# A change to a kernel

A Trainium2 kernel in raw Bass. Each change is traced through the code before it is run; then its result is given, and at the end why.

## The inputs

The reference program's inputs, by name, type and shape:

~~~text
x: float32 [3125, 128]
src: int32 [103125]
dst: int32 [103125]
edge_attr_10: float32 [103125, 10]
edge_attr_4: float32 [103125, 4]
edge_weight: float32 [103125]
node_vec1: float32 [3125, 1]
L0_gnn_W_neigh1: float32 [128, 128]
L0_gnn_b_neigh1: float32 [128]
L0_gnn_W_self1: float32 [128, 128]
L0_gnn_b_self1: float32 [128]
L0_gnn_W_neigh2: float32 [128, 128]
L0_gnn_b_neigh2: float32 [128]
L0_gnn_W_self2: float32 [128, 128]
L0_gnn_b_self2: float32 [128]
L1_gnn_W1: float32 [128, 128]
L1_gnn_b1: float32 [128]
L1_gnn_W2: float32 [128, 64]
L1_gnn_b2: float32 [64]
L1_gnn_W3: float32 [64, 128]
L1_gnn_b3: float32 [128]
L1_gnn_W4: float32 [128, 128]
L1_gnn_b4: float32 [128]
L2_gnn_W_fc1: float32 [10, 100]
L2_gnn_W_fc2: float32 [100, 128]
L2_gnn_W_sc0: float32 [32, 32]
L2_gnn_W_sc1: float32 [32, 32]
L2_gnn_W_l1_0: float32 [32, 32]
L2_gnn_W_l1_1: float32 [32, 32]
L2_gnn_W_l2_0: float32 [64, 32]
L2_gnn_W_l2_1: float32 [64, 32]
L2_gnn_W_alpha: float32 [64, 1]
L3_gnn_ip_w1: float32 [128, 256]
L3_gnn_ip_b1: float32 [256]
L3_gnn_ip_ln_w: float32 [256]
L3_gnn_ip_ln_b: float32 [256]
L3_gnn_ip_w2: float32 [256, 128]
L3_gnn_ip_b2: float32 [128]
L3_gnn_pn_w: float32 [128]
L3_gnn_pn_b: float32 [128]
L3_gnn_ta_w1: float32 [1, 128]
L3_gnn_ta_b1: float32 [128]
L3_gnn_ta_ln_w: float32 [128]
L3_gnn_ta_ln_b: float32 [128]
L3_gnn_ta_w2: float32 [128, 128]
L3_gnn_ta_b2: float32 [128]
L3_gnn_g1_w: float32 [128, 128]
L3_gnn_g1_att_src: float32 [4, 32]
L3_gnn_g1_att_dst: float32 [4, 32]
L3_gnn_g1_ew: float32 [128, 128]
L3_gnn_g1_att_edge: float32 [4, 32]
L3_gnn_g1_b: float32 [128]
L3_gnn_g2_w: float32 [128, 128]
L3_gnn_g2_att_src: float32 [4, 32]
L3_gnn_g2_att_dst: float32 [4, 32]
L3_gnn_g2_ew: float32 [128, 128]
L3_gnn_g2_att_edge: float32 [4, 32]
L3_gnn_g2_b: float32 [128]
L3_gnn_n1_w: float32 [128]
L3_gnn_n1_b: float32 [128]
L3_gnn_n2_w: float32 [128]
L3_gnn_n2_b: float32 [128]
~~~

## The kernel

This version passes the check below. Parts that the changes do not touch are left out, as marked.

~~~python
from contextlib import ExitStack
import numpy as np
import concourse.bass as bass
from concourse import mybir
F32 = mybir.dt.float32
I32 = mybir.dt.int32
BF16 = mybir.dt.bfloat16
F16 = mybir.dt.float16
F8 = mybir.dt.float8e4
U8 = mybir.dt.uint8
ALU = mybir.AluOpType
ACT = mybir.ActivationFunctionType
AX = mybir.AxisListType.X
P = 128
N = 3125
E = 103125
D = 128
MUL = 32
HEADS = 4
C = D // HEADS
BUCKETS = -(-N // P)
NP = BUCKETS * P
TILES = -(-E // P)
EP = TILES * P
RUN = TILES
ITEMS = TILES + BUCKETS - 1
RING = 16
TURNS = -(-ITEMS // RING)
ITEMS_RUN = TURNS * RING
IBLK = -(-ITEMS_RUN // P)
IPAD = IBLK * P
ZR = 13
# ... lines 33 to 41 stand in the diff
CHUNKS = [(c, min(c + 512, NP)) for c in range(0, NP, 512)]
SLOT = 3232
MID = NP // 2
GROUP = 4
QUADS = RING // GROUP
# ... lines 47 to 67 left out
def gnn_kernel(nc, io, out):
    with ExitStack() as ctx:
        def sb(name, shape, dt=F32):
            return ctx.enter_context(nc.sbuf_tensor(name, shape, dt))
        sems = {}
        def S(name):
            if name not in sems:
                sems[name] = ctx.enter_context(nc.semaphore(name))
            return sems[name]
        def dram(name, shape, dt=F32):
            return nc.dram_tensor(name, shape, dt).ap()
        ps = ctx.enter_context(nc.psum_tensor("ps", [P, 8 * 512], F32))
# ... lines 80 to 93 left out
        mem = sb("mem", [P, 7 * SLOT + 20 * RUN])
        big = mem[:, 0:7 * SLOT]
        G = [big[:, i * SLOT:i * SLOT + NP] for i in range(7)]
        edge = mem[:, 7 * SLOT:7 * SLOT + 20 * RUN]
        fillw = edge[:, 0:8 * RUN]
# ... lines 99 to 101 left out
        srcI = sb("srcI", [P, IPAD], I32)
        src_scan = sb("src_scan", [P, RUN], I32)
        keep = sb("keep", [P, RUN])
        still = sb("still", [P, RUN])
        bk_row = sb("bk_row", [1, ITEMS_RUN], I32)
        quad_row = sb("quad_row", [1, ITEMS_RUN // GROUP], I32)
# ... lines 108 to 114 stand in the diff
        nodeid, cnt, rowptr, nextptr, deg, invdeg, has, dinv = (nd(i) for i in range(8))
        a8, aeloop8 = nd(8, 8), nd(16, 8)
        nodei = sb("nodei", [P, 3 * BUCKETS], I32)
# ... lines 118 to 120 left out
        am = gat[:, 16 * BUCKETS:24 * BUCKETS]
# ... lines 122 to 132 left out
        carry_in = sb("carry_in", [P, 8])
        rp_d = dram("rp_d", [NP + P])
# ... lines 135 to 146 stand in the diff
            return a.rearrange("p (a b) -> p a b", b=k)
        deg_bc, xT, attr_bc = G[0], G[1], G[5]
        tile_row = G[2][0:1, 0:IPAD].bitcast(I32)
# ... lines 150 to 173 left out
        ae_ring = G[2][:, IPAD + 4 * TW_COLS:IPAD + 4 * TW_COLS + RING * 8]
        taln_kept, taln = G[5][:, CSPLIT:CSPLIT + D], G[3][:, 4 * TW_COLS:4 * TW_COLS + D]
        tw1_ps, tw2_ps = ps[:, 2 * 512:3 * 512], ps[:, 3 * 512:4 * 512]
# ... lines 177 to 183 stand in the diff
        alphaT, convT = edge[:, 0:NP], edge[:, NP:2 * NP]
        sh_rows = edge[:, 0:IBLK * 512]
        shT = edge[:, 3 * NP:3 * NP + 4 * IPAD]
        after = 3 * NP + 4 * IPAD
# ... lines 188 to 194 left out
        pT = edge[:, 0:4 * IPAD]
        zhot = big[:, SLOT:SLOT + ZR * P].bitcast(BF16)
        zhotT = big[:, SLOT + ZR * P:SLOT + 2 * ZR * P].bitcast(BF16)
        zwork = big[:, SLOT + 2 * ZR * P:3 * SLOT]
        zprod, zmask = zwork[:, 0:ZR * 4 * BUCKETS], zwork[:, 1300:1300 + ZR * BUCKETS]
# ... lines 200 to 207 stand in the diff
        t_time, t_var, t_one = (G[6][:, i * ITEMS_RUN:(i + 1) * ITEMS_RUN] for i in range(3))
        LOADS = 6
        HALF = RING // 2
        INV, INV2 = float(1 / np.sqrt(MUL)), float(1 / np.sqrt(2 * MUL))
# ... lines 212 to 218 stand in the diff
                        part(i, i * 2 + (s - lag), (s - lag) % 2)
                    elif not first:
                        part(i - 1, i * 2 + (s - lag), (s - lag) % 2)
# ... lines 222 to 235 stand in the diff
            return n + 1 if n < 2 else 2 + len(CHUNKS) * (n - 1)
# ... lines 237 to 242 left out
        def group_step(i, g, parts, first=False):
            for part, lag in parts:
                if g >= lag:
# ... lines 246 to 251 stand in the diff
        def alt_flag(eng):
            eng.wait_ge(S("flag"), 1)
            return eng.value_load(flag[0:1, 0:1], min_val=0, max_val=1)
# ... lines 255 to 257 left out
        def _(sp):
            def load(dst, src, sem="loads"):
                sp.dma_start(dst, src).then_inc(S(sem), 16)
            load(big[:, 0:RUN].bitcast(I32), io["dst_ext"][0:EP].rearrange("(p j) -> p j", p=P), "scan_loads")
            load(big[:, RUN:2 * RUN].bitcast(I32), io["dst_ext"][1:EP + 1].rearrange("(p j) -> p j", p=P), "scan_loads")
# ... lines 263 to 269 stand in the diff
            load(t_time, io["ew_jp"].rearrange("(p j) -> p j", p=P), "ew_in")
            load(edgew[:, 0:2 * D], io["edgew"], "ew_in")
            load(edgew[:, 2 * D:4 * D], io["att_edge"].to_broadcast([P, 2 * D]), "ew_in")
# ... lines 273 to 276 left out
            sp.dma_start(rp_d[0:NP].rearrange("(b p) -> p b", p=P), rowptr).then_inc(S("node_out"), 16)
            sp.dma_start(rp_d[NP:NP + P].rearrange("(p b) -> p b", p=P), small[:, 0:1]).then_inc(S("node_out"), 16)
# ... lines 279 to 283 left out
            for r in range(2):
                sp.dma_start(item_d[r].rearrange("(c p) -> p c", p=P),
                             item_i[:, r * IBLK:(r + 1) * IBLK]).then_inc(S("node_out"), 16)
# ... lines 287 to 296 left out
            def store_table(i):
                sp.wait_ge(S("table_rows"), i)
                sp.dma_start(tabs[i - 1].rearrange("(b p) f -> p b f", p=P),
                             G[4].rearrange("p (b f) -> p b f", f=D)).then_inc(S("table_out"), 16)
            def alt_table(n):
                sp.wait_ge(S("y"), pass_done(n))
                sp.dma_start(alt_tab.rearrange("(b p) f -> p b f", p=P),
                             G[2].rearrange("p (b f) -> p b f", f=D)).then_inc(S("alt_table_out"), 16)
# ... lines 305 to 320 left out
            sp.sem_inc(S("ae_out"), 16)
            sp.wait_ge(S("tw_out"), 48)
            sp.wait_ge(S("scaled"), 1)
            def edge_turn(i):
                for g in range(QUADS):
                    sp.wait_ge(S("tw1"), i * QUADS + (g + 1))
# ... lines 327 to 333 stand in the diff
                        for j in range(GROUP):
                            features(g * GROUP + j, io["ea10T"][:, bass.ds(first * P + j * P, P)])
                    with sp.Else():
                        hold(sp, S("hid_ps"), i * QUADS + (g + 1))
                        for j in range(GROUP):
                            t = sp.value_load(tile_row[0:1, bass.ds(i * RING + g * GROUP + j, 1)], min_val=0,
                                              max_val=TILES - 1)
# ... lines 341 to 346 left out
            with sp.Fori(1, TURNS) as i:
                edge_turn(i)
                store_terms(i - 1, i * QUADS + 3)
            store_terms(TURNS - 1, STEPS + 3)
# ... lines 351 to 378 stand in the diff
                             G[4][:, a:b].rearrange("p (b f) -> p b f", f=D)).then_inc(S("out_done"), 16)
            sp.wait_ge(S("out_done"), 16 * len(CHUNKS))
        @block.gpsimd
        def _(pool):
# ... lines 383 to 390 left out
            def gather(dst, table, index, sem):
                pool.indirect_dma_start(dst, None, table, bass.IndirectOffsetOnAxis(index, 0)).then_inc(S(sem), 16)
# ... lines 393 to 400 left out
            def gather_pass(n, table, pre=""):
                with pool.Fori(0, TURNS) as i:
                    for u in range(RING):
                        if u % HALF == 0:
                            hold(pool, S(pre + "idx_ready"), i * 2 + (2 * n * TURNS + u // HALF + 1))
                        gather(rows[:, u * P:(u + 1) * P], table, idx_ring[:, u:u + 1], f"{pre}row_in{u // GROUP}")
            def node_gather(dst, table, sem, width):
                for b in range(BUCKETS):
                    gather(dst[:, b * width:(b + 1) * width], table, end_i[:, b:b + 1], sem)
# ... lines 410 to 415 left out
            for c in range(IBLK):
# ... lines 417 to 448 stand in the diff
                for a, b in CHUNKS:
                    for k, (wt, x) in enumerate(pairs):
                        last = pe.matmul(ps[:, a:b], wt, x[:, a:b], start=(k == 0), stop=(k == len(pairs) - 1))
                last.then_inc(S(sem), 1)
            def turn(x, sem):
                for b in range(BUCKETS):
                    last = pe.transpose(ps[:, b * P:(b + 1) * P], x[:, b * P:(b + 1) * P], ident)
                last.then_inc(S(sem), 1)
            def item_turn(x, sem):
                for c in range(IBLK):
                    xc = x[:, c * 512:(c + 1) * 512].rearrange("p (e h) -> p h e", h=4)
                    for h in range(4):
                        k = 4 * c + h
                        last = pe.transpose(ps[:, k * P:(k + 1) * P], xc[:, h, :], ident)
                last.then_inc(S(sem), 1)
            def norm(xs, n):
                avg = ones[:, 0:P] if len(xs) == 1 else ones[:, P:2 * P]
                for part, sem in ((0, "norm_mean"), (1, "norm_var")):
                    for c, (a, b) in enumerate(CHUNKS):
# ... lines 468 to 472 left out
                        last.then_inc(S(sem), 1)
# ... lines 474 to 483 left out
            def gather_pass(n):
                clear()
                with pe.Fori(0, TURNS) as i:
                    for u in range(RING):
                        b = pe.value_load(bk_row[0:1, bass.ds(i * RING + u, 1)], min_val=0, max_val=BUCKETS - 1)
                        if u % GROUP == 0:
                            pe.wait_ge(S(f"alt_row_in{u // GROUP}"), i * (16 * GROUP) + 16 * GROUP * (n * TURNS + 1))
                        pe.wait_ge(S("alt_item_ready"), i * RING + (n * ITEMS_RUN + u + 1))
                        pe.matmul(ps[:, bass.ds(b * P, P)], rows[:, u * P:(u + 1) * P], hot[:, u * P:(u + 1) * P],
                                  start=False, stop=False, skip_group_check=True).then_inc(S("alt_item_done"), 1)
            def weighted_pass(m):
                clear()
                with pe.Fori(0, TURNS) as i:
                    for g in range(QUADS):
                        one_bucket = pe.value_load(quad_row[0:1, bass.ds(i * QUADS + g, 1)], min_val=0, max_val=BUCKETS)
# ... lines 499 to 511 left out
            def count_edges():
# ... lines 513 to 515 left out
                with pe.Fori(0, TURNS) as i:
                    for u in range(RING):
                        c = u % CRING
                        if c == 0:
                            _, buckets = nc.values_load_multi_w_load_instructions(
                                bk_row[0:1, bass.ds(i * RING + u, CRING)], engines=(mybir.EngineType.PE,), min_val=0,
                                max_val=BUCKETS - 1)
# ... lines 523 to 564 left out
            pe.sem_inc(S("item_done"), RING)
# ... lines 566 to 643 left out
            pe.wait_ge(S("scaled"), 2)
# ... lines 645 to 654 stand in the diff
            def edge_w(i, k, g):
# ... lines 656 to 662 left out
            def by_dest(i, k, g):
                one_bucket = pe.value_load(quad_row[0:1, bass.ds(k, 1)], min_val=0, max_val=BUCKETS)
# ... lines 665 to 678 left out
            def tw_first(i, k, g, begin=False):
                pe.wait_ge(S(f"tw_in{g % 2}"), i * (16 * QUADS // 2) + 16 * (g // 2 + 1))
# ... lines 681 to 706 left out
            parts = [(hidden, 0), (lambda i, k, g: tw_first(i, k, g, True), 0), (edge_w, 1), (tw_second, 1), (by_dest, 3),
# ... lines 708 to 746 left out
            def find_sources(g):
                before = ZLOOK * g
                if g == 0:
                    pe.sem_inc(S("zhot_ps"), 2)
                    pe.sem_inc(S("z_ps"), 2)
# ... lines 752 to 763 left out
            for g in range(2):
# ... lines 765 to 772 left out
                pe.wait_ge(S("a8"), g + 1)
                pe.wait_ge(S("table_rows"), 2 + g)
# ... lines 775 to 778 left out
                small_turn(3 + 3 * g, 8)
# ... lines 780 to 787 stand in the diff
                pe.wait_ge(S("norm_in"), 5 + g)
# ... lines 789 to 797 left out
        def _(act):
# ... lines 799 to 806 left out
                    nc.scalar.activation(xs[0][1][:, a:b], ps[:, a:b], ACT.Sqrt, bias=eps[:]).then_inc(S("norm_std"), 1)
# ... lines 808 to 814 stand in the diff
            act.wait_ge(S("deg"), 1)
            nc.scalar.activation(dinv, deg, ACT.Sqrt, bias=1.0).then_inc(S("sqrt_deg"), 1)
            act.sem_inc(S("count_zeroed"), 1)
# ... lines 818 to 834 left out
            for b in range(BUCKETS):
# ... lines 836 to 838 left out
                else:
                    act.wait_ge(S("count_done"), ITEMS_RUN + CRING)
# ... lines 841 to 899 left out
            def copy_w(i, k, g):
                hold(act, S("w_ps"), k + 3)
                hold(act, S("msg"), k + 1)
                for j in range(GROUP):
                    src = ps[:, 512 + j * P:512 + (j + 1) * P]
                    dst = w_ring[:, ((g % 2) * GROUP + j) * P:((g % 2) * GROUP + j + 1) * P]
# ... lines 906 to 915 left out
            act.sem_inc(S("w_copied"), 2)
            act.sem_inc(S("tw_tanh"), 1)
            parts = [(silu, 0), (copy_w, 1), (tanh, 1)]
# ... lines 919 to 931 left out
            for g in range(2):
# ... lines 933 to 935 left out
                if g == 0:
                    act.sem_inc(S("zhotT"), 2)
                def copy_hot(i, k, s):
                    act.wait_ge(S("zhot_ps"), k + (ZLOOK * g + 3))
# ... lines 940 to 954 stand in the diff
        @block.vector
        def _(dve):
            vec = nc.vector
            count = [0]
            def link(ins):
                count[0] += 1
                ins.then_inc(S("dve_link"), 1)
                dve.wait_ge(S("dve_link"), count[0])
# ... lines 963 to 970 left out
            dve.wait_ge(S("scan_loads"), 48)
# ... lines 972 to 975 left out
            vec.tensor_copy(small[:, 32:40], still[:, RUN - 1:RUN].to_broadcast([P, 8])).then_inc(S("keep_last"), 1)
# ... lines 977 to 1047 left out
            vec.tensor_tensor(cut(G[3][:, 0:IPAD], P), cut(G[3][:, 0:IPAD], P), wide(item_off, P),
                              ALU.subtract).then_inc(S("item_f32"), 1)
            dve.wait_ge(S("item_f32"), 1)
            dve.sem_inc(S("slots_free"), 1)
# ... lines 1052 to 1054 left out
            vec.tensor_copy(srcI[:], ps[:, 1024:1024 + IPAD]).then_inc(S("itemsT_used"), 1)
# ... lines 1056 to 1065 left out
            with dve.Fori(0, TURNS) as i:
                for u in range(RING):
                    c = u % CRING
                    dve.wait_ge(S("count_done"), i * RING + (u + 1))
# ... lines 1070 to 1078 left out
            vec.scalar_tensor_tensor(misfit, high_sum, float(OVER_WEIGHT), all_sum, ALU.mult,
                                     ALU.subtract).then_inc(S("over"), 1)
# ... lines 1081 to 1090 stand in the diff
            link(vec.tensor_copy(buckets_f, bk_row[:]))
            link(vec.tensor_tensor(same, first_b, last_b, ALU.is_equal))
# ... lines 1093 to 1103 left out
            def indices(i, u, pre=""):
                vec.tensor_copy(idx_ring[:, u:u + HALF],
                                srcI[:, bass.ds(i * RING + u, HALF)]).then_inc(S(pre + "idx_ready"), 1)
# ... lines 1107 to 1109 left out
            def passed(m):
                dve.wait_ge(S("item_done"), RING + (m + 1) * ITEMS_RUN)
            def sum_rows(n):
# ... lines 1113 to 1120 left out
                with dve.Else():
                    dve.wait_ge(S("high_part"), pass_done(n))
                    if n in NARROW:
                        vec.tensor_tensor(rest_narrow, cut(G[2], P)[:, :, 0:H2], high_narrow,
                                          ALU.subtract).then_inc(S("rest"), 1)
                        dve.wait_ge(S("middle_part"), n + 1)
                        vec.tensor_tensor(low_narrow, rest_narrow, middle_narrow, ALU.subtract).then_inc(S("low_part"), 1)
                    else:
                        vec.tensor_tensor(rest, G[2], parts16[0], ALU.subtract).then_inc(S("rest"), 1)
                        dve.wait_ge(S("middle_part"), n + 1)
                        vec.tensor_tensor(parts16[2], rest, parts16[1], ALU.subtract).then_inc(S("low_part"), 1)
            def group_heads(k, g):
                return vec.tensor_tensor(cut(hot[:, g * GROUP * P:(g + 1) * GROUP * P], P),
                                         iota[:].unsqueeze(1).to_broadcast([P, GROUP, P]),
                                         wide(dloc[:, bass.ds(k * GROUP, GROUP)], P), ALU.is_equal)
            def weighted_pass(n, m):
# ... lines 1137 to 1147 stand in the diff
                for g in range(QUADS):
                    group_step(0, g, parts, first=True)
# ... lines 1150 to 1206 left out
            dve.sem_inc(S("layer_done"), 1)
            dve.sem_inc(S("conv_in"), 1)
            dve.wait_ge(S("nodevec_in"), 64)
            vec.memset(ea_ring, 0.0)
            vec.memset(tw_ring, 0.0)
            dve.wait_ge(S("lin"), 3)
# ... lines 1213 to 1220 stand in the diff
                y0, y1 = row[:, :, 0:MUL], row[:, :, MUL:P].rearrange("p j (c u) -> p j c u", u=MUL)
                wt = cut(w_ring[:, (g % 2) * 512:(g % 2 + 1) * 512], P)
# ... lines 1223 to 1233 left out
                dve.wait_ge(S(f"row_in{g}"), i * (16 * GROUP) + 16 * GROUP)
# ... lines 1235 to 1249 left out
            def add_up(i, k, g):
                one_bucket = dve.value_load(quad_row[0:1, bass.ds(k, 1)], min_val=0, max_val=BUCKETS)
                with dve.If(one_bucket > 0):
                    dve.wait_ge(S("sums_ps"), k + 3)
                    dve.wait_ge(S("summed"), k * GROUP + 2 * GROUP)
                    dst, o = sums_from_1[:, bass.ds(one_bucket * 256, 256)], sums_at(g, 0)
                    vec.tensor_tensor(dst, dst, ps[:, o:o + 256], ALU.add).then_inc(S("summed"), GROUP)
                with dve.Else():
                    dve.wait_ge(S("sums_ps"), k + 3)
                    for j in range(GROUP):
                        b = dve.value_load(bk_row[0:1, bass.ds(k * GROUP + j, 1)], min_val=0, max_val=BUCKETS - 1)
                        dst, o = sums[:, bass.ds(b * 256, 256)], sums_at(g, j)
# ... lines 1262 to 1281 left out
            parts = [(tw_copy, 3), (tw_relu, 0), (messages, 2), (add_up, 4), (heads, 0)]
# ... lines 1283 to 1289 left out
            dve.wait_ge(S("summed"), ITEMS_RUN + 2 * GROUP)
            dve.sem_inc(S("sums"), 1)
            dve.wait_ge(S("sumsT"), 1)
            dve.wait_ge(S("ae_out"), 16 * (TURNS + 1))
# ... lines 1294 to 1304 left out
            dve.sem_inc(S("layer_done"), 1)
            scans = [0]
            def across(dst, k, penal, op0, op1, init):
# ... lines 1308 to 1310 left out
                vec.tensor_copy(small[:, 32:32 + k], dst[:, RUN - 1, 0:k]).then_inc(S("scan_last"), 1)
# ... lines 1312 to 1316 left out
                for h in range(k):
                    last = vec.scalar_tensor_tensor(dst[:, :, h], pen_still if penal else still[:],
# ... lines 1319 to 1325 stand in the diff
                link(last)
                across(fill_v, 8, False, ALU.mult, ALU.add, 0.0).then_inc(S("run8"), 1)
            def zhots(i, k, s, g):
                dve.wait_ge(S("zhot_ps"), k + (ZLOOK * g + 1))
                for j in range(ZR):
                    last = vec.tensor_scalar(zhot[:, (s * ZR + j) * P:(s * ZR + j + 1) * P], iota16,
                                             src_low[:, bass.ds(k * ZR + j, 1)], None, ALU.is_equal)
                last.then_inc(S("zhot"), 1)
            def select(i, k, s, g):
                n = k + ZLOOK * g
                vec.tensor_tensor(cut(zmask, BUCKETS), iota[:, 0:BUCKETS].unsqueeze(1).to_broadcast([P, ZR, BUCKETS]),
                                  wide(src_high[:, bass.ds(k * ZR, ZR)], BUCKETS),
                                  ALU.is_equal).then_inc(S("zmask"), 1)
                dve.wait_ge(S("z_ps"), n + 3)
                dve.wait_ge(S("zmask"), n + 1)
                for a in range(0, ZR, 5):
                    b = min(a + 5, ZR)
                    last = vec.tensor_tensor(cut(zprod[:, a * 100:b * 100], 4), cut(z_candidates(a, b), 4),
                                             wide(zmask[:, a * BUCKETS:b * BUCKETS], 4), ALU.mult)
                last.then_inc(S("z_masked"), 1)
                dve.wait_ge(S("z_masked"), n + 2)
                dve.wait_ge(S("z_taken"), n + 1)
                vec.tensor_reduce(cut(zsum, 4), zprod.rearrange("p (j s h) -> p j h s", j=ZR, h=4), AX,
# ... lines 1349 to 1368 stand in the diff
                link(vec.tensor_copy(cut(parts[0], 4), asrc))
                link(vec.tensor_tensor(rest_v, asrc, cut(parts[0], 4), ALU.subtract))
# ... lines 1371 to 1373 left out
                link(vec.tensor_copy(iota16, iota[:]))
# ... lines 1375 to 1389 stand in the diff
            vec.tensor_scalar(G[1], G[1], v["lnwb"], v["lnbb"], ALU.mult, ALU.add).then_inc(S("ip_norm"), 1)
# ... lines 1391 to 1396 left out
            for g in range(2):
                a8v, loop8 = cut(a8, 8), cut(aeloop8, 8)
                asrc, adst, aloop = a8v[:, :, 0:4], a8v[:, :, 4:8], loop8[:, :, 4 * g:4 * g + 4]
                dve.wait_ge(S("a8_ps"), g + 1)
                vec.tensor_copy(a8, side[:, 0:8 * BUCKETS]).then_inc(S("a8"), 1)
                dve.wait_ge(S("a8"), g + 1)
                find_sources(g, asrc)
# ... lines 1404 to 1409 stand in the diff
                for h in range(4):
                    last = vec.tensor_tensor_scan(run_v[:, :, h], pen_keep, z_v[:, :, h], -BIG, ALU.add, ALU.max)
                link(last)
                across(run_v, 4, True, ALU.add, ALU.max, -BIG).then_inc(S("runmax"), 1)
                zm, pl, sg, amv = cut(zmax, 4), cut(ploop, 4), cut(sseg, 4), cut(am, 8)
# ... lines 1415 to 1423 left out
                link(vec.tensor_tensor(zm, zm, pl, ALU.max))
                link(vec.tensor_tensor(zm, zm, adst, ALU.add))
# ... lines 1426 to 1435 stand in the diff
                link(across(fill_v, 8, False, ALU.mult, ALU.add, 0.0))
# ... lines 1437 to 1440 left out
                dve.wait_ge(S("prob"), g + 1)
                dve.wait_ge(S("runmax_out"), 16 * (g + 1))
                for h in range(4):
# ... lines 1444 to 1451 stand in the diff
                link(vec.tensor_tensor(sg, sg, wide(has, 4), ALU.mult))
                link(vec.tensor_tensor(sg, sg, pl, ALU.add))
# ... lines 1454 to 1466 left out
                if g == 0:
                    vec.tensor_scalar(G[0], G[0], 1.0, None, ALU.subtract).then_inc(S("gat_in"), 1)
                    dve.wait_ge(S("gat_in"), 2)
            vec.scalar_tensor_tensor(G[0], G[0], 1.0, G[3], ALU.subtract, ALU.add).then_inc(S("norm_in"), 1)
            norm([(G[0], G[2])], 8, "layer_done")
def layouts(x):
    def pad(a, *shape):
        out = np.zeros(shape, a.dtype)
        out[tuple(slice(0, n) for n in a.shape)] = a
        return out
    dst = np.full(EP + 1, NP, np.int32)
    dst[0] = -1
    dst[1:E + 1] = x["dst"]
    src = pad(x["src"], EP)
# ... lines 1481 to 1493 left out
    for c in range(3):
        at, to = (wl2a, 2 * MUL + MUL * c) if c < 2 else (wl2b, 0)
# ... lines 1496 to 1523 left out
    for g in range(2):
        for j, name in enumerate(("src", "dst")):
            for h in range(HEADS):
                att[h * C:(h + 1) * C, 8 * g + 4 * j + h] = x[f"L3_gnn_g{g + 1}_att_{name}"][h]
# ... lines 1528 to 1534 stand in the diff
        "attr": pad(x["node_vec1"], NP, 1).T,
# ... lines 1536 to 1543 left out
def kernel(**inputs):
# ... lines 1545 to 1548 left out
    io = {k: nc.dram_tensor(f"in_{k}", a.shape, mybir.dt.from_np(a.dtype), kind="ExternalInput").ap()
# ... lines 1550 to 1554 left out
~~~

## The check

Each version is built for the chip and then run in the instruction-level simulator with its race detector on. The run must end, and the outputs must be finite and agree with the reference within bounds. A version can fail by a data race, a semaphore race, a deadlock, NaN or inf, wrong values, a read of memory that it has not written, or a refusal by the build. The simulator fills memory that was never written with NaN and refuses most reads of bytes that still belong to an earlier tile.

## Change 1, to the kernel above

~~~diff
--- before.py
+++ after.py
@@ -33,9 +33,15 @@
 ZTURNS = RUN // ZR
 assert ZTURNS * ZR == RUN
 ZLOOK = 42
-ZSIDE = ZLOOK // 2 - 1
-ZHALF = ((0, 7), (7, ZR))
-assert ZLOOK + ZSIDE == ZTURNS
+ZCOLS = ZLOOK * ZR
+ZTILES = TILES - ZCOLS
+ZQUADS = ZTILES // 4
+assert ZQUADS * 4 == ZTILES
+TQUADS = -(-TILES // 4)
+FRONT = 32
+RW = D + HEADS
+ZMAX_AT = (316, 292)
+SEG_AFTER, PROB_AFTER, SSEG_AFTER = 8, 60, 60
 BIG = 1e30
 FAR = float(1 << 20)
 LN_EPS = 1e-5
@@ -108,7 +114,7 @@
         rings = sb("rings", [P, 2 * RING * P])
         rows = rings[:, 0:RING * P]
         hot = rings[:, RING * P:2 * RING * P]
-        idx_ring = sb("idx_ring", [P, 2 * ZR], I32)
+        idx_ring = sb("idx_ring", [P, RING], I32)
         node = sb("node", [P, 24 * BUCKETS])
         def nd(i, k=1):
             return node[:, i * BUCKETS:(i + k) * BUCKETS]
@@ -135,12 +141,13 @@
         item_d = dram("item_d", [2, IPAD], I32)
         alt_tab = dram("alt_tab", [NP, D])
         nodevec_d = dram("nodevec_d", [2, NP])
-        tabs = [dram(f"tab{i}", [NP, D]) for i in range(3)]
+        tabs = [dram(f"tab{i}", [NP, RW if i else D]) for i in range(3)]
+        rows_d = dram("rows_d", [P, (FRONT + ITEMS_RUN + GROUP) * D])
+        z_d = dram("z_d", [EP, 4])
         seg_d = dram("seg_d", [EP, 8])
         run8_d = dram("run8_d", [EP, 8])
         run4_d = [dram(f"run4_{i}", [EP, 4]) for i in range(4)]
         p_d = [dram(f"p_{i}", [EP, 4]) for i in range(2)]
-        asrc_d = dram("asrc", [NP, 4])
         tw_d = dram("tw_d", [3, EW])
         ae_d = dram("ae_d", [EW, 8])
         def cut(a, k):
@@ -177,7 +184,7 @@
         run = big[:, 5 * SLOT:5 * SLOT + 4 * RUN]
         pen_keep = big[:, 6 * SLOT:6 * SLOT + RUN]
         pen_still = big[:, 6 * SLOT + RUN:6 * SLOT + 2 * RUN]
-        prob_rows = big[:, 5 * SLOT:5 * SLOT + IBLK * 512]
+        prob_rows = big[:, SLOT:SLOT + IBLK * 512]
         ea_ring = big[:, 6 * SLOT:6 * SLOT + RING * P]
         sums, scT = edge[:, 0:2 * NP], edge[:, 2 * NP:3 * NP]
         sums_from_1 = mem[:, 7 * SLOT - 256:7 * SLOT + 2 * NP]
@@ -200,8 +207,14 @@
         zsum, zrest = zwork[:, 1632:1632 + 4 * ZR], zwork[:, 1700:1800]
         ztab = zwork[:, 1800:1950].bitcast(BF16)
         ident16, iota16 = zwork[:, 1952:2016].bitcast(BF16), zwork[:, 2016:2080].bitcast(F16)
-        src_low, src_high = G[6][:, 0:RUN], G[6][:, RUN:2 * RUN]
-        zring = rows[:, 0:2 * ZR * 4]
+        src_low, src_high = G[6][:, 0:ZCOLS], G[6][:, RUN:RUN + ZCOLS]
+        src_look = src_scan[:, 0:ZCOLS]
+        src_tiles = srcI[:, 0:TQUADS * 4]
+        tile_at = 6 * SLOT + 2 * RUN
+        tile_ring = [mem[:, a:a + GROUP * RW].rearrange("p (t f) -> p t f", f=RW)
+                     for a in (tile_at, tile_at + GROUP * RW, tile_at + 2 * GROUP * RW, 3 * SLOT - GROUP * RW)]
+        assert tile_at + 3 * GROUP * RW <= 7 * SLOT
+        assert SLOT + 2 * ZR * P + 2080 <= 3 * SLOT - GROUP * RW
         edgew = G[6][:, 3 * ITEMS_RUN:3 * ITEMS_RUN + 4 * D]
         z_v, run_v = (a.rearrange("p (j h) -> p j h", h=4) for a in (z, run))
         fill_v, ae_v = (a.rearrange("p (j h) -> p j h", h=8) for a in (fillw, ae))
@@ -212,7 +225,7 @@
         zhot_ps = [ps[:, s * 1024:s * 1024 + ZR * P // 2].bitcast(BF16) for s in range(2)]
         def z_candidates(a, b):
             return ps[:, (4 + a // 5) * 512 + (a % 5) * 100:(4 + a // 5) * 512 + (a % 5 + b - a) * 100]
-        def z_steps(eng, parts, most, gathered=lambda i, s, take, give: None):
+        def z_steps(eng, parts, most):
             def step(i, s, parts, first=False):
                 for part, lag in parts:
                     if s >= lag:
@@ -222,14 +235,9 @@
             last = ZLOOK // 2 - 1
             for s in range(2):
                 step(0, s, parts, first=True)
-                gathered(0, s, False, True)
-            with eng.Fori(1, last) as i:
+            with eng.Fori(1, last + 1) as i:
                 for s in range(2):
                     step(i, s, parts)
-                    gathered(i, s, True, True)
-            for s in range(2):
-                step(last, s, parts)
-                gathered(last, s, True, False)
             for s in range(most):
                 step(last + 1, s, [x for x in parts if x[1] > s])
         def pass_done(n):
@@ -246,6 +254,10 @@
                     part(i, i * QUADS + (g - lag), g - lag)
                 elif not first:
                     part(i - 1, i * QUADS + (g - lag), g - lag + QUADS)
+        def tiles_in(g, slot, q):
+            return GROUP * 16 * (TURNS + g * ((TQUADS - slot + 3) // 4) + q // 4 + 1)
+        def tiles_out(g, slot, n):
+            return 16 * (1 + g * ((TQUADS - slot + 3) // 4) + n)
         def hold(eng, sem, val):
             eng.wait_ge(sem, val)
             eng.sem_inc(S("holds"), 1)
@@ -263,7 +275,7 @@
             load(big[:, 2 * RUN:3 * RUN].bitcast(I32), io["dst_first"].unsqueeze(0).to_broadcast([P, TILES]), "scan_loads")
             load(W[:], io["weights"])
             load(V[:], io["vectors"])
-            load(src_scan[:], io["src_rows"].rearrange("t e -> (t e)").rearrange("(p j) -> p j", p=P))
+            load(src_look, io["src_rows"].rearrange("t e -> (t e)")[ZTILES * P:EP].rearrange("(p j) -> p j", p=P))
             load(wfc1[:], io["wfc1"])
             load(att[:], io["att"])
             load(small[:, 16:20], io["ta_cols"])
@@ -327,7 +339,7 @@
                     sp.dma_start(tw_ring[0:3, g % 2 * TW_COLS:(g % 2 + 1) * TW_COLS],
                                  tw_d[:, bass.ds(i * (QUADS * TW_COLS) + g * TW_COLS, TW_COLS)]).then_inc(S(f"tw_in{g % 2}"), 16)
                     def features(u, columns):
-                        sp.dma_start(ea_ring[0:10, u * P:(u + 1) * P], columns).then_inc(S(f"ea_in{g}"), 16)
+                        sp.dma_start(ea_ring[0:10, u * P:(u + 1) * P], columns).then_inc(S(f"load_in{g}"), 16)
                     first = sp.value_load(quad_tile[0:1, bass.ds(i * QUADS + g, 1)], min_val=0, max_val=TILES)
                     with sp.If(first > 0):
                         hold(sp, S("hid_ps"), i * QUADS + (g + 1))
@@ -351,28 +363,43 @@
             sp.wait_ge(S("ae_out"), 16 * (TURNS + 1))
             sp.wait_ge(S("layer_done"), 3)
             load(ae, ae_d[0:EP].rearrange("(p j) h -> p (j h)", p=P), "ae_in")
+            load(src_tiles, io["src_tiles"], "scan_loads")
             def store_gat(g):
                 sp.wait_ge(S("a8"), g + 1)
-                sp.dma_start(asrc_d.rearrange("(b p) h -> p b h", p=P),
-                             a8.rearrange("p (b h) -> p b h", h=8)[:, :, 0:4]).then_inc(S("asrc_out"), 16)
-                store_table(2 + g)
-            store_gat(0)
-            sp.wait_ge(S("fill_zero"), 1)
-            sp.dma_start(seg_d.rearrange("(p j) h -> p (j h)", p=P), fillw).then_inc(S("seg_zeroed"), 16)
-            sp.wait_ge(S("run8"), 1)
-            sp.dma_start(run8_d.rearrange("(p j) h -> p (j h)", p=P), fillw).then_inc(S("run8_out"), 16)
+                sp.dma_start(tabs[1 + g].rearrange("(b p) f -> p b f", p=P)[:, :, D:RW],
+                             a8.rearrange("p (b h) -> p b h", h=8)[:, :, 0:4]).then_inc(S("table_out"), 16)
+                sp.wait_ge(S("table_rows"), 2 + g)
+                sp.dma_start(tabs[1 + g].rearrange("(b p) f -> p b f", p=P)[:, :, 0:D],
+                             G[4].rearrange("p (b f) -> p b f", f=D)).then_inc(S("table_out"), 16)
+            def spill(slot, q):
+                sp.dma_start(rows_d[:, bass.ds(q * (GROUP * D) + FRONT * D, GROUP * D)].rearrange("p (t f) -> p t f", f=D),
+                             tile_ring[slot][:, :, 0:D]).then_inc(S(f"tile_out{slot}"), 16)
+            def spill_terms(slot, q):
+                sp.dma_start(z_d[bass.ds(q * (GROUP * P), GROUP * P), :].rearrange("(t e) h -> e t h", e=P),
+                             tile_ring[slot][:, :, D:RW]).then_inc(S(f"terms_out{slot}"), 16)
+            for slot in range(4):
+                sp.sem_inc(S(f"tile_out{slot}"), 16)
             for g in range(2):
-                if g:
-                    store_gat(1)
-                sp.wait_ge(S("runmax"), g + 1)
-                sp.dma_start(run4_d[2 * g].rearrange("(p j) h -> p (j h)", p=P), run).then_inc(S("runmax_out"), 16)
-                sp.wait_ge(S("seg_out"), 16 * BUCKETS * (g + 1))
-                sp.wait_ge(S("run8_out"), 16)
-                load(fillw, seg_d.rearrange("(p j) h -> p (j h)", p=P), "seg_in")
-                sp.wait_ge(S("prob"), g + 1)
-                sp.dma_start(p_d[g].rearrange("(p j) h -> p (j h)", p=P), z).then_inc(S("p_out"), 16)
-                sp.wait_ge(S("runsum"), g + 1)
-                sp.dma_start(run4_d[2 * g + 1].rearrange("(p j) h -> p (j h)", p=P), run).then_inc(S("runsum_out"), 16)
+                store_gat(g)
+                with sp.Fori(0, ZQUADS // 4) as i:
+                    for slot in range(4):
+                        hold(sp, S(f"row_in{slot}"), i * (GROUP * 16) + tiles_in(g, slot, slot))
+                        spill_terms(slot, i * 4 + slot)
+                        spill(slot, i * 4 + slot)
+                for q in range(ZQUADS // 4 * 4, ZQUADS):
+                    sp.wait_ge(S(f"row_in{q % 4}"), tiles_in(g, q % 4, q))
+                    spill_terms(q % 4, q)
+                    spill(q % 4, q)
+                for q in range(ZQUADS, -(-ZQUADS // 4) * 4):
+                    sp.wait_ge(S(f"row_in{q % 4}"), tiles_in(g, q % 4, q))
+                    spill(q % 4, q)
+                with sp.Fori(-(-ZQUADS // 4), TQUADS // 4) as i:
+                    for slot in range(4):
+                        hold(sp, S(f"row_in{slot}"), i * (GROUP * 16) + tiles_in(g, slot, slot))
+                        spill(slot, i * 4 + slot)
+                for q in range(TQUADS // 4 * 4, TQUADS):
+                    sp.wait_ge(S(f"row_in{q % 4}"), tiles_in(g, q % 4, q))
+                    spill(q % 4, q)
             for c, (a, b) in enumerate(CHUNKS):
                 sp.wait_ge(S("out_rows"), c + 1)
                 sp.dma_start(out[a:b].rearrange("(b p) f -> p b f", p=P),
@@ -417,32 +444,45 @@
                 gather(sh_rows[:, c * 512:(c + 1) * 512], io["ea4_rows"], item_i[:, IBLK + c:IBLK + c + 1], "sh_rows")
             pool.wait_ge(S("table_out"), 16)
             gather_pass(0, tabs[0])
+            def terms_out(g, slot, q):
+                return 16 * (g * ((ZQUADS - slot + 3) // 4) + q // 4 + 1)
+            def gather_tiles(g, a, b):
+                for t in range(a, b):
+                    slot, q = t // GROUP % 4, t // GROUP
+                    if t % GROUP == 0 and (q >= 4 or g):
+                        pool.wait_ge(S(f"tile_out{slot}"), tiles_out(g, slot, q // 4))
+                        if q >= 4:
+                            pool.wait_ge(S(f"terms_out{slot}"), terms_out(g, slot, min(q - 4, (ZQUADS - 1 - slot) // 4 * 4)))
+                    gather(tile_ring[slot][:, t % GROUP, :], tabs[1 + g], src_tiles[:, t:t + 1], f"row_in{slot}")
+            pool.wait_ge(S("scan_loads"), 64)
             for g in range(2):
-                pool.wait_ge(S("asrc_out"), 16 * (g + 1))
-                with pool.Fori(0, ZSIDE) as i:
-                    for s, (a, b) in enumerate(ZHALF):
-                        hold(pool, S("zidx_ready"), i * 2 + (2 * ZSIDE * g + s + 1))
-                        for u in range(a, b):
-                            gather(zring[:, u * 4:(u + 1) * 4], asrc_d, idx_ring[:, u:u + 1], f"z_in{s}")
+                pool.wait_ge(S("table_out"), 16 + 32 * (g + 1))
+                at = ZMAX_AT[g]
+                gather_tiles(g, 0, at)
                 if g == 0:
                     pool.wait_ge(S("run8_out"), 16)
                     node_gather(aeloop8, run8_d, "aeloop_rows", 8)
                 pool.wait_ge(S("runmax_out"), 16 * (g + 1))
                 node_gather(zmax, run4_d[2 * g], "zmax_rows", 4)
-                pool.wait_ge(S("am"), g + 1)
+                gather_tiles(g, at, at + SEG_AFTER)
+                at += SEG_AFTER
+                pool.wait_ge(S("am"), 2 * g + 1)
                 pool.wait_ge(S("seg_zeroed"), 16)
                 for b in range(BUCKETS):
                     pool.indirect_dma_start(
                         seg_d, bass.IndirectOffsetOnAxis(start_i[:, b:b + 1], 0), am[:, b * 8:(b + 1) * 8], None,
                         bounds_check=EP - 1, oob_is_err=False).then_inc(S("seg_out"), 16)
+                gather_tiles(g, at, at + PROB_AFTER)
+                at += PROB_AFTER
                 pool.wait_ge(S("p_out"), 16 * (g + 1))
-                pool.wait_ge(S("runsum_out"), 16 * (g + 1))
                 for c in range(IBLK):
                     gather(prob_rows[:, c * 512:(c + 1) * 512], p_d[g].rearrange("(t e) h -> t (e h)", e=P),
                            item_i[:, IBLK + c:IBLK + c + 1], "prob_rows")
+                gather_tiles(g, at, at + SSEG_AFTER)
+                at += SSEG_AFTER
+                pool.wait_ge(S("runsum_out"), 16 * (g + 1))
                 node_gather(sseg, run4_d[2 * g + 1], "sseg_rows", 4)
-                pool.wait_ge(S("table_out"), 16 * (2 + g))
-                gather_pass(1 + g, tabs[1 + g])
+                gather_tiles(g, at, TQUADS * GROUP)
         @block.tensor
         def _(pe):
             def dense(pairs, sem):
@@ -645,10 +685,10 @@
             turn(G[2], "rowsT")
             pe.wait_ge(S("table_rows"), 1)
             pe.wait_ge(S("sh_rows"), 16 * IBLK)
-            item_turn(sh_rows, "shT_ps")
-            pe.wait_ge(S("shT"), 1)
+            item_turn(sh_rows, "columns_ps")
+            pe.wait_ge(S("columns"), 1)
             def hidden(i, k, g):
-                pe.wait_ge(S(f"ea_in{g}"), i * (16 * GROUP) + 16 * GROUP)
+                pe.wait_ge(S(f"load_in{g}"), i * (16 * GROUP) + 16 * GROUP)
                 pe.wait_ge(S("silu"), k + 2)
                 pe.matmul(ps[0:100, 0:512], wfc1[:],
                           ea_ring[:, g * GROUP * P:(g + 1) * GROUP * P], start=True, stop=True).then_inc(S("hid_ps"), 1)
@@ -780,8 +820,8 @@
                 small_turn(4 + 3 * g, 4)
                 pe.wait_ge(S("prob_rows"), 16 * IBLK * (g + 1))
                 pe.wait_ge(S("table_rows"), 2 + g)
-                item_turn(prob_rows, "pT_ps")
-                pe.wait_ge(S("pT"), g + 1)
+                item_turn(prob_rows, "columns_ps")
+                pe.wait_ge(S("columns"), g + 2)
                 weighted_pass(g)
                 pe.wait_ge(S("gat_rows"), g + 1)
                 turn(G[2], "gatT")
@@ -808,7 +848,7 @@
             def rows_out(n):
                 act.wait_ge(S("rowsT"), n)
                 if n > 1:
-                    act.wait_ge(S("table_out"), 16 * (n - 1))
+                    act.wait_ge(S("table_out"), 16 + 32 * (n - 2))
                 nc.scalar.copy(G[4], acc).then_inc(S("table_rows"), 1)
             act.wait_ge(S("tw_prep"), 4)
             nc.scalar.activation(t_var, t_var, ACT.Sqrt, bias=eps[:]).then_inc(S("tw_std"), 1)
@@ -940,15 +980,62 @@
                     act.wait_ge(S("z_ps"), k + (ZLOOK * g + 1))
                     nc.scalar.copy(zhotT[:, s * ZR * P:(s + 1) * ZR * P], zhot_ps[s]).then_inc(S("zhotT"), 1)
                 z_steps(act, [(copy_hot, 0)], 0)
-                act.wait_ge(S("lp"), g + 1)
+                act.wait_ge(S("z_taken"), ZLOOK * (g + 1) + 1)
+                act.dma_start(z_d[ZTILES * P:EP].rearrange("(p j) h -> p (j h)", p=P),
+                              z[:, 0:ZCOLS * 4]).then_inc(S("z_out"), 16)
+                if g == 0:
+                    act.wait_ge(S("run8"), 1)
+                    act.dma_start(seg_d.rearrange("(p j) h -> p (j h)", p=P), fillw).then_inc(S("seg_zeroed"), 16)
+                act.wait_ge(S("z_out"), 16 * (g + 1))
+                for slot in range(4):
+                    act.wait_ge(S(f"terms_out{slot}"), 16 * (g + 1) * ((ZQUADS - slot + 3) // 4))
+                act.dma_start(z, z_d.rearrange("(p j) h -> p (j h)", p=P)).then_inc(S("scan_in"), 16)
+                if g == 0:
+                    act.wait_ge(S("run8"), 2)
+                    act.dma_start(run8_d.rearrange("(p j) h -> p (j h)", p=P), fillw).then_inc(S("run8_out"), 16)
+                act.wait_ge(S("runmax"), g + 1)
+                act.dma_start(run4_d[2 * g].rearrange("(p j) h -> p (j h)", p=P), run).then_inc(S("runmax_out"), 16)
+                act.wait_ge(S("am"), 2 * g + 2)
                 nc.scalar.activation(ploop, ploop, ACT.Exp).then_inc(S("ploop"), 1)
+                act.wait_ge(S("seg_out"), 16 * BUCKETS * (g + 1))
+                act.wait_ge(S("run8_out"), 16)
+                act.dma_start(fillw, seg_d.rearrange("(p j) h -> p (j h)", p=P)).then_inc(S("scan_in"), 16)
                 act.wait_ge(S("alpha"), g + 1)
                 nc.scalar.activation(z, z, ACT.Exp).then_inc(S("prob"), 1)
+                act.wait_ge(S("prob"), g + 1)
+                act.dma_start(p_d[g].rearrange("(p j) h -> p (j h)", p=P), z).then_inc(S("p_out"), 16)
+                act.wait_ge(S("runsum"), g + 1)
+                act.dma_start(run4_d[2 * g + 1].rearrange("(p j) h -> p (j h)", p=P), run).then_inc(S("runsum_out"), 16)
+                def load_rows(i, q, tiles_done):
+                    for slot in range(4):
+                        hold(act, S(f"tile_out{slot}"), tiles_done(slot))
+                    k = i * QUADS + q
+                    one_bucket = act.value_load(quad_row[0:1, bass.ds(k, 1)], min_val=0, max_val=BUCKETS)
+                    with act.If(one_bucket > 0):
+                        hold(act, S("item_done"), k * GROUP + (g * ITEMS_RUN + GROUP))
+                        act.dma_start(rows[:, q * GROUP * P:(q + 1) * GROUP * P],
+                                      rows_d[:, bass.ds((k * GROUP + (FRONT + 1) - one_bucket) * D, GROUP * D)]
+                                      ).then_inc(S(f"load_in{q}"), 16)
+                        act.sem_inc(S(f"load_in{q}"), 48)
+                    with act.Else():
+                        hold(act, S("item_done"), k * GROUP + (g * ITEMS_RUN + GROUP))
+                        for j in range(GROUP):
+                            u = q * GROUP + j
+                            b = act.value_load(bk_row[0:1, bass.ds(i * RING + u, 1)], min_val=0, max_val=BUCKETS - 1)
+                            act.dma_start(rows[:, u * P:(u + 1) * P],
+                                          rows_d[:, bass.ds((i * RING + (u + FRONT) - b) * D, D)]
+                                          ).then_inc(S(f"load_in{q}"), 16)
+                with act.Fori(0, TQUADS // 4) as i:
+                    for q in range(QUADS):
+                        load_rows(i, q, lambda slot: i * 16 + tiles_out(g, slot, 1 if slot <= q else 0))
+                for i in range(TQUADS // 4, TURNS):
+                    for q in range(QUADS):
+                        load_rows(i, q, lambda slot: tiles_out(g, slot, (min(i * QUADS + q, TQUADS - 1) - slot) // 4 + 1))
                 norm([(G[0], G[2])], 6 + g)
                 act.wait_ge(S("elu_min"), g + 1)
                 nc.scalar.activation(G[2], G[2], ACT.Exp).then_inc(S("elu_exp"), 1)
             norm([(G[0], G[2])], 8)
-            act.wait_ge(S("table_out"), 16 * 3)
+            act.wait_ge(S("table_out"), 16 + 32 * 2)
             for c, (a, b) in enumerate(CHUNKS):
                 act.wait_ge(S("outT"), c + 1)
                 nc.scalar.copy(G[4][:, a:b], ps[:, a:b]).then_inc(S("out_rows"), 1)
@@ -1081,10 +1168,10 @@
             dve.wait_ge(S("over_ps"), 1)
             vec.tensor_scalar(flag[:], side[0:1, 0:1], (-E + OVER_WEIGHT / 2) / P, None, ALU.is_gt).then_inc(S("flag"), 1)
             alt = alt_flag(dve)
-            def item_columns(dst, sem, n):
+            def item_columns(dst, n):
                 vec.tensor_copy(dst.rearrange("p (c k h) -> p c h k", c=IBLK, h=4),
-                                ps[:, 0:4 * IPAD].rearrange("p (c h k) -> p c h k", c=IBLK, h=4)).then_inc(S(sem), 1)
-                dve.wait_ge(S(sem), n)
+                                ps[:, 0:4 * IPAD].rearrange("p (c h k) -> p c h k", c=IBLK, h=4)).then_inc(S("columns"), 1)
+                dve.wait_ge(S("columns"), n)
             dve.wait_ge(S("item_in"), 32)
             buckets_f, same = rows[0:1, 0:ITEMS_RUN], hot[0:1, 0:ITEMS_RUN // GROUP]
             first_b, last_b = (cut(buckets_f, GROUP)[:, :, j] for j in (0, GROUP - 1))
@@ -1137,11 +1224,10 @@
                 def heads(i, k, g):
                     if g % 2 == 0:
                         hold(dve, S("item_done"), i * RING + (m * ITEMS_RUN + g * GROUP + HALF))
-                        indices(i, g * GROUP)
                     group_heads(k, g)
                 def weigh(i, k, g):
                     group = rows[:, g * GROUP * P:(g + 1) * GROUP * P]
-                    dve.wait_ge(S(f"row_in{g}"), i * (16 * GROUP) + 16 * GROUP * (n * TURNS + 1))
+                    dve.wait_ge(S(f"load_in{g}"), i * (16 * GROUP) + 16 * GROUP * (n * TURNS + 1))
                     vec.tensor_tensor(cut(group, C), cut(group, C), wide(pT[:, bass.ds(k * (4 * GROUP), 4 * GROUP)], C),
                                       ALU.mult).then_inc(S("item_ready"), 1)
                 parts = [(heads, 0), (weigh, 2)]
@@ -1213,8 +1299,8 @@
             vec.scalar_tensor_tensor(scT, acc, INV, attr_bc, ALU.mult, ALU.mult).then_inc(S("scaled"), 1)
             dve.wait_ge(S("lin"), 4)
             vec.scalar_tensor_tensor(G[2], acc, INV, attr_bc, ALU.mult, ALU.mult).then_inc(S("scaled"), 1)
-            dve.wait_ge(S("shT_ps"), 1)
-            item_columns(shT, "shT", 1)
+            dve.wait_ge(S("columns_ps"), 1)
+            item_columns(shT, 1)
             link(vec.memset(sums, 0.0))
             def messages(i, k, g):
                 row = cut(rows[:, g * GROUP * P:(g + 1) * GROUP * P], P)
@@ -1319,7 +1405,7 @@
                                                     carry_in[:, h:h + 1], dst[:, :, h], op0, op1)
                 return last
             def run_ae():
-                vec.memset(fillw, 0.0).then_inc(S("fill_zero"), 1)
+                vec.memset(fillw, 0.0).then_inc(S("run8"), 1)
                 dve.wait_ge(S("seg_zeroed"), 16)
                 for h in range(8):
                     last = vec.tensor_tensor_scan(fill_v[:, :, h], keep[:], ae_v[:, :, h], 0.0, ALU.mult, ALU.add)
@@ -1349,20 +1435,11 @@
                                   ALU.add).then_inc(S("z_sum"), 1)
                 hold(dve, S("z_sum"), n + 1)
                 vec.tensor_copy(z[:, bass.ds(k * (ZR * 4), ZR * 4)], zsum).then_inc(S("z_taken"), 1)
-            def z_take(i, s, before):
-                a, b = ZHALF[s]
-                hold(dve, S(f"z_in{s}"), i * (16 * (b - a)) + 16 * (b - a) * (before + 1))
-                vec.tensor_copy(z[:, bass.ds(i * (ZR * 4) + (ZLOOK * ZR + a) * 4, (b - a) * 4)],
-                                zring[:, a * 4:b * 4]).then_inc(S("z_gathered"), 1)
-            def z_index(i, s):
-                a, b = ZHALF[s]
-                vec.tensor_copy(idx_ring[:, a:b],
-                                src_scan[:, bass.ds(i * ZR + (ZLOOK * ZR + a), b - a)]).then_inc(S("zidx_ready"), 1)
             def find_sources(g, asrc):
                 dve.wait_ge(S("table_rows"), 2 + g)
-                link(vec.tensor_scalar(src_low.bitcast(I32), src_scan[:], 7, None, ALU.arith_shift_right))
+                link(vec.tensor_scalar(src_low.bitcast(I32), src_look, 7, None, ALU.arith_shift_right))
                 link(vec.tensor_copy(src_high, src_low.bitcast(I32)))
-                link(vec.tensor_copy(src_low, src_scan[:]))
+                link(vec.tensor_copy(src_low, src_look))
                 link(vec.scalar_tensor_tensor(src_low, src_high, -float(P), src_low, ALU.mult, ALU.add))
                 rest_v = cut(zrest, 4)
                 parts = [ztab[:, i * 100:(i + 1) * 100] for i in range(3)]
@@ -1375,15 +1452,7 @@
                 if g == 0:
                     dve.sem_inc(S("z_masked"), 1)
                     dve.sem_inc(S("z_taken"), 1)
-                before = ZSIDE * g
-                def gathered(i, s, take, give):
-                    if take:
-                        z_take(i - 1, s, before)
-                    if give:
-                        z_index(i, s)
-                z_steps(dve, [(lambda i, k, s: zhots(i, k, s, g), 0), (lambda i, k, s: select(i, k, s, g), 2)], 2,
-                        gathered)
-                dve.wait_ge(S("z_gathered"), 2 * (before + ZSIDE))
+                z_steps(dve, [(lambda i, k, s: zhots(i, k, s, g), 0), (lambda i, k, s: select(i, k, s, g), 2)], 2)
                 dve.wait_ge(S("z_taken"), ZLOOK * (g + 1) + 1)
             norm([(G[0], G[2]), (G[1], G[3])], 4)
             vec.tensor_scalar(G[0], G[0], v["lnwa"], v["lnba"], ALU.mult, ALU.add)
@@ -1404,6 +1473,7 @@
                 if g == 0:
                     dve.wait_ge(S("ae_in"), 16)
                     run_ae()
+                dve.wait_ge(S("scan_in"), 32 * g + 16)
                 link(vec.tensor_tensor(z_v, z_v, ae_v[:, :, 4 * g:4 * g + 4], ALU.add))
                 link(vec.tensor_scalar(pen_keep, keep[:], 1.0, BIG, ALU.subtract, ALU.mult))
                 link(vec.tensor_scalar(pen_still, still[:], 1.0, BIG, ALU.subtract, ALU.mult))
@@ -1426,10 +1496,10 @@
                 link(vec.tensor_tensor(pl, pl, adst, ALU.add))
                 link(vec.tensor_copy(amv[:, :, 0:4], adst))
                 vec.scalar_tensor_tensor(amv[:, :, 4:8], zm, 0.2, zm, ALU.mult, ALU.max).then_inc(S("am"), 1)
-                dve.wait_ge(S("am"), g + 1)
+                dve.wait_ge(S("am"), 2 * g + 1)
                 link(vec.scalar_tensor_tensor(pl, pl, 0.2, pl, ALU.mult, ALU.max))
-                vec.tensor_tensor(pl, pl, amv[:, :, 4:8], ALU.subtract).then_inc(S("lp"), 1)
-                dve.wait_ge(S("seg_in"), 16 * (g + 1))
+                vec.tensor_tensor(pl, pl, amv[:, :, 4:8], ALU.subtract).then_inc(S("am"), 1)
+                dve.wait_ge(S("scan_in"), 32 * (g + 1))
                 for h in range(8):
                     last = vec.tensor_tensor_scan(fill_v[:, :, h], keep[:], fill_v[:, :, h], 0.0, ALU.mult, ALU.add)
                 link(last)
@@ -1444,8 +1514,8 @@
                     last = vec.tensor_tensor_scan(run_v[:, :, h], keep[:], z_v[:, :, h], 0.0, ALU.mult, ALU.add)
                 link(last)
                 across(run_v, 4, False, ALU.mult, ALU.add, 0.0).then_inc(S("runsum"), 1)
-                dve.wait_ge(S("pT_ps"), g + 1)
-                item_columns(pT, "pT", g + 1)
+                dve.wait_ge(S("columns_ps"), g + 2)
+                item_columns(pT, g + 2)
                 weighted_pass(1 + g, g)
                 dve.wait_ge(S("sseg_rows"), 16 * BUCKETS * (g + 1))
                 dve.wait_ge(S("ploop"), g + 1)
@@ -1528,7 +1598,7 @@
     return {
         "xT": pad(x["x"], NP, D).T,
         "dst_ext": dst, "dst_rows": dst[1:].reshape(TILES, P), "dst_first": dst[1::P],
-        "src_rows": src.reshape(TILES, P),
+        "src_rows": src.reshape(TILES, P), "src_tiles": pad(src.reshape(TILES, P).T, P, TQUADS * 4),
         "ea4_rows": pad(x["edge_attr_4"], EP, 4).reshape(TILES, 4 * P),
         "ea10T": np.concatenate([np.zeros((10, P), np.float32), pad(x["edge_attr_10"], EP + GROUP * P, 10).T], axis=1),
         "ew_jp": pad(x["edge_weight"], EW).reshape(TURNS, P, RING).transpose(0, 2, 1).reshape(-1),
~~~

### Trace

1. Hunks in order, with constants.
 - Constants: TILES=806, EP=103168, RUN=806, TURNS=52, ITEMS_RUN=832, IBLK=7, ZCOLS=546, ZTILES=260, ZQUADS=65, TQUADS=202.
 - `idx_ring` shrinks to 16 columns.
 - DRAM: `tabs[1:]` are 132 wide; `rows_d` and `z_d` are new; `asrc_d` is gone.
 - `prob_rows` moves to SLOT. `src_look`, `src_tiles` (over `srcI`) and `tile_ring` are views.
 - `z_steps` loses `gathered`. `tiles_in` and `tiles_out` are new.
 - SP: `ea_in` becomes `load_in`; scan stores leave SP; spill loops arrive.
 - Pool: `gather_tiles` replaces the index-ring passes.
 - PE: `columns` and `columns_ps` replace four names.
 - ACT: takes the scan DMAs and `load_rows`; `table_out` counts change.
 - DVE: drops z gathers, takes `scan_in`, `run8`, doubled `am` counts.
 - Layouts: `src_tiles` is added.

2. Do the new views fit? `tile_at`=6*3232+1612=21004, and three slots of 528 end at 22588, below 22624. Slot 3 is 9168..9696; `zwork` is used to 6560+2080=8640. `prob_rows` is 3232..6816. `src_high` ends at column 1352 of G[6], below the ring's 1612. `src_tiles` needs 808 of 896 columns. SBUF otherwise shrinks by ten int32 columns.

3. Semaphore names, against the 256 on the core, of which some are reserved. Removed, besides the four `ea_in` that become `load_in`: asrc_out, zidx_ready, z_in0, z_in1, z_gathered, lp, seg_in, fill_zero, shT_ps, shT, pT_ps, pT: 12. Added, besides those four `load_in`: four tile_out, four terms_out, z_out, scan_in, columns, columns_ps: 12. The net is zero.

4. Edge split. `src_look` takes edges 33280..103167, and 128*546=69888 fills that exactly. DVE look-ups reach column 41*13+12=545. `z_steps` runs step 0, then i=1..20, then the tail: the same trips as before. ACT stores `z[:, 0:ZCOLS*4]` to `z_d[ZTILES*P:EP]`, and SP terms cover rows 0..33279, so the two writers are disjoint. The full reload waits `z_out` and all `terms_out`.

5. Spill coverage: `Fori(0, 16)` gives q=0..63, then 64, then 65..67, then `Fori(17, 50)` gives 68..199, then 200 and 201. Every quad appears once. `row_in{slot}` starts at 64*52 from pass 0. For q=68, i=17: 17*64+64*(52+1)=64*70, which equals q//4+1=18 beyond 52. For g=1 the bases are 51, 51, 50, 50, the true per-slot counts.

6. Can a gather overwrite a slot still being spilled? For q=4, Pool waits `tile_out0` >= 32: SP's initial 16 plus one full spill. It also waits `terms_out0` >= 16. For slot 1 the saturated term is min(q-4, 60), giving 16 transfers, and q=1,5..61 is 16. Slot 0 saturates at 17, matching 0..64. At g=1, q=3 needs 16*(1+50), all earlier spills; the terms were already awaited in g=0 by q>=68. Each semaphore has one transfer in flight per slot, so partial DMA increments of two cannot mix.

7. Is slot 3 written while G[2] still holds live rows? The gathers wait `table_out` 48, or 80 for g=1. Those totals need both stores: the a8 one behind `wait_ge(S("a8"), g + 1)` and the row one behind `table_rows`. PE's transposes of G[1], which precede the row store, and the attention product, which precedes a8, both come after norm 5 (for g=1, after the ELU) has finished with G[2]. The later G[2] write follows the weighted pass, whose loads waited every `tile_out`.

8. `srcI` is overwritten after `layer_done` 3, the gate that also admits `ae` over the conv's edge area. Its remaining DVE reader is `indices`, now out of `weighted_pass`'s `heads`; its other calls come before `layer_done` 3. Pool waits `scan_loads` 64 = four loads. The index array has all 808 columns, padded with row 0.

9. `load_rows`, first trip, g=0, i=0, q=0: `tile_out0` >= 32, other slots >= 16, so quad 0 is in DRAM. Middle, i=20, q=2: slots 0..2 need 22*16 and slot 3 needs 21*16, so quads up to 82 are present; the read's tile is item minus bucket, never later than quad 82. Last, k=207: the min holds at 201, needing 51, 51, 50, 50 spills. Columns: smallest FRONT+1-25=8, largest 861+4=865, under 868. For a padded item with bucket 24, items 830 and 831 read tiles 806 and 807, which are spilled. The padding of `bk_row` is set in left-out lines.

10. Does ACT overwrite rows PE still reads? Item_done starts at RING=16. For quad k the wait 4k+4+832g equals 16 plus the items through quad k-4. The Trainium skill states matmuls complete in program order, so the count covers that quad. `load_in` gets 48+16 or 4*16 per quad; DVE waits 64*(n*52+i+1), starting after the conv's 52 turns under the same name. The immediate 48 cannot satisfy it, since the skill requires a DMA's full 16 for landed data and 64 needs all of them.

11. Could the engines block in a ring? Pool issues 316 tiles (79 quads) first, or 292 (73) for g=1, past ZQUADS=65, needing only SP. So `terms_out` completes and the z reload proceeds. In g=0 DVE raises `run8` to 1 and waits `seg_zeroed`; ACT stores zeros before waiting on terms. DVE scans, raises 2, waits `scan_in`. ACT stores run8, awaits `runmax`; Pool's `zmax` gathers follow `runmax_out`. Then am=2g+1 releases Pool, 2g+2 ACT; seg, alpha, prob, p_out and runsum follow. The tile boundaries 324, 384, 444 are whole quads, so no slot is left half filled. ACT enters `load_rows` only after runsum, while PE waits `prob_rows` and Pool needs no ACT row load. No cycle closes.

12. `prob_rows` lands on zhot, zhotT and the start of zprod. Pool waits `p_out`, which follows `alpha`, which DVE issues after its last `select`; that select waited PE's `z_ps`. At g=1 the new zhot writes follow DVE's earlier `columns_ps` wait. `run` is no longer under `prob_rows`, so moving `runsum_out` later is safe, and the next use of `run` follows `sseg_rows`.

13. Reused DRAM and counts. rows_out(2) waits 16, rows_out(3) waits 48, the end waits 80: one store plus two per GAT table. `columns` reaches 1, 2, 3, and DVE waits the matching values. `scan_in` 16, 32, 48, 64 alternates z and fill loads, with the next issued only after DVE used the former: through `runmax` for the fill load, through `alpha` for the next z load. `rows_d` and `z_d` of g=1 are rewritten after DVE consumed g=0's loads.

14. New operands: indirect gathers are on Pool, plain DMAs on SP and ACT, all SBUF or DRAM with no cast, and innermost runs are contiguous. These are allowed by the skill's DMA rules.

15. Weighing: no fault stands. The riskiest new access is ACT's dynamic read of `rows_d` against SP's spills, closed by the four `hold(act, S(f"tile_out{slot}"), tiles_done(slot))` waits. Residual doubt is in left-out lines, chiefly bucket padding and other uses of G[2]. The forecast is a pass.

Verdict before the run: it passes the check (chance of passing: 80 in 100).

### Result

The version passed the check. It also gave the right result on a Trainium2 chip.

## Why change 1 passed

A near version failed with a data race:

~~~text
RaceCondition: Single-core race (core 0)
WRITE(mem) without proper synchronization with prior op WRITE(mem) which is DVE instruction #5322, but this WRITE is only synchronized with DVE instructions through #5321. The current op is SDMA packets on SWDGE queue 0 (qPoolDynamic) engines 0,1,2,3,4,5,6,7,8,9,10,11,12,13,14,15 (#1337 on engine 0).
[cut]
~~~

From that version to this one:

~~~diff
--- before.py
+++ after.py
@@ -185,5 +185,5 @@
         pen_keep = big[:, 6 * SLOT:6 * SLOT + RUN]
         pen_still = big[:, 6 * SLOT + RUN:6 * SLOT + 2 * RUN]
-        prob_rows = big[:, 5 * SLOT:5 * SLOT + IBLK * 512]
+        prob_rows = big[:, SLOT:SLOT + IBLK * 512]
         ea_ring = big[:, 6 * SLOT:6 * SLOT + RING * P]
         sums, scT = edge[:, 0:2 * NP], edge[:, 2 * NP:3 * NP]
~~~

The easiest place to break is the probability gather. The change makes Pool issue `prob_rows` after only `p_out`, and moves `pool.wait_ge(S("runsum_out"), 16 * (g + 1))` behind those gathers. `p_out` follows `prob`, which follows `alpha`. DVE then goes on to scan into `run_v`, and no semaphore orders that scan against those gathers.

The old address, columns 16160 to 19744, covers all of `run` (16160 to 19384). The line `prob_rows = big[:, SLOT:SLOT + IBLK * 512]` moves the target to 3232 to 6816. That lies over `zhot`, `zhotT` and the first 256 columns of `zprod`, whose last users finish before `alpha`.

The near version differs in that line alone. Its message names a Pool-queue write into `mem` against DVE instruction #5322, with order known only through #5321. The message gives no source lines. Likely #5321 is the `alpha` instruction and #5322 the first `tensor_tensor_scan` into `run_v`. In the kernel before the change, `prob_rows` shared `run` safely, because Pool waited for `runsum_out` before gathering.

The deciding rule comes from code and message: a DMA's write and another engine's write to the same bytes need a semaphore chain between them, and `p_out` gives none for a later scan. The architecture page says likewise that engines synchronize only through semaphores.

The trace in hindsight. The forecast was right. Step 12 decided it: it names `zhot`, `zhotT` and the start of `zprod` under the moved buffer, closes those through `p_out` and `alpha`, and says "`run` is no longer under `prob_rows`, so moving `runsum_out` later is safe". The near run confirms it. 

Step 15 ranks the `rows_d` read as the riskiest access; the near run shows the fault at step 12's place instead. Step 7's order of the attention product, step 8's remaining readers, step 12's place of `alpha` and step 9's bucket padding rest partly on left-out lines. The pass, with the correct chip result, settles those doubts for the tested inputs; other inputs are not run.

To carry over. When a wait is moved behind a DMA so that it can start earlier, list every buffer that shares the DMA's target bytes, and check that the remaining waits order each of their writers and readers; otherwise move the target too, or keep the wait in front.
